# A change to a kernel

A Trainium2 kernel in Tile. Each change is traced through the code before it is run; then its result is given, and at the end why.

## The inputs

From the reference program:

~~~python
kernel_name = 'mk_seq_postln_d2_jaxref_r4_2f2ebc'
~~~

The reference program's inputs, by name, type and shape:

~~~text
L0_attn_x: float32 [8, 512, 256]
L0_attn_past_kv: float32 [16, 16, 16]
L0_attn_W_qkv: float32 [256, 768]
L0_attn_gn_weight: float32 [16]
L0_attn_gn_bias: float32 [16]
L0_ffn_W_fc: float32 [1024, 256]
L0_ffn_ln_w: float32 [1024]
L0_ffn_ln_b: float32 [1024]
L0_ffn_W_proj: float32 [256, 1024]
L1_attn_Wq: float32 [256, 256]
L1_attn_Wk: float32 [256, 256]
L1_attn_Wv: float32 [256, 256]
L1_attn_lambda_params: float32 [4]
L1_attn_g1: float32 [256]
L1_attn_g2: float32 [16]
L1_attn_g3: float32 [256]
L1_attn_W1: float32 [256, 256]
L1_attn_W2: float32 [256, 256]
L1_ffn_w_router: float32 [256, 8]
L1_ffn_wi: float32 [8, 256, 1024]
L1_ffn_wo: float32 [8, 1024, 256]
~~~

## The kernel

This version passes the check below. Parts that the changes do not touch are left out, as marked.

~~~python
import bisect
import heapq
from contextlib import ExitStack
import numpy as np
import concourse.bass as bass
import concourse.tile as tile
from concourse import mybir
from concourse._compat import with_exitstack
F32 = mybir.dt.float32
F32R = mybir.dt.float32r
I32 = mybir.dt.int32
AF = mybir.ActivationFunctionType
ALU = mybir.AluOpType
AX = mybir.AxisListType
PSUM = bass.MemoryType.PSUM
DRAM = bass.MemoryType.DRAM
P = 128
B, S, D = 8, 512, 256
NC = S // P
NK = D // P
H, HD = 16, 16
FF = 1024
NF = FF // P
E = 8
G = 2
NT = B * S // P
CAP = 160
TT = NT // G
TG = TT * P
NE2 = E // 2
NSLOT = NE2 * 3 * P
NJ = NSLOT // P
COLS = [P, P, 2 * CAP - 2 * P]
LN_EPS = 1e-5
RMS_EPS = float(np.finfo(np.float32).eps)
LAMBDA_INIT = 0.8 - 0.6 * float(np.exp(-0.3 * 0))
QK_SCALE = 1.0 / float(np.sqrt(D // 2))
PAST_SCALE = float(H * HD)
KEY_MIN = -87.33654
def _constants():
    gamma = 1.0 - 2.0 ** (-5.0 - np.arange(H, dtype=np.float64))
    i = np.arange(P)
    hp = i // HD
    heads2 = np.stack([hp, hp + 8], 1)
    other = heads2[(i + P // 2) % P]
    begin = np.arange(E) // 2 * 3 * P + np.arange(E) % 2 * CAP
    tabs = {
        "ident": np.eye(P),
        "triu": i[:, None] <= i[None, :],
        "ones": np.ones((P, P)),
        "qdec": gamma[heads2][:, :, None] ** i[None, None, :],
        "qinv": gamma[heads2][:, :, None] ** -i.astype(np.float64)[None, None, :],
        "gdec": gamma[other] ** P,
        "blockg": (hp[:, None] % 4 == hp[None, :64])[:, None, :] * (gamma[other] ** P)[:, :, None],
        "headsel": heads2[:, :, None] == np.arange(H)[None, None, :],
        "parity": np.stack([hp % 2 == 0, hp % 2 == 1], 1),
        "second": np.stack([i % HD >= HD // 2, i % HD < HD // 2], 1),
        "tokmask": (i[:, None] % 8 == i[None, :] % 8) * QK_SCALE,
        "iotam": np.tile(np.arange(E) - E, (P, 1)),
        "base": np.tile((begin + P - 1) / P, (P, 1)),
        "limit": np.tile(begin + P - 1 + CAP, (P, 1)),
        "foursel": (i[:, None] % 32 == np.arange(2 * NJ)[None, :]),
        "iota": np.tile(i, (P, 1)),
        "tokid": np.arange(TT)[None, :] * P + i[:, None] + 1,
    }
    at, n = {}, 0
    for k, v in tabs.items():
        w = v.size // P
        at[k] = (n, n + w)
        n += w
    flat = np.concatenate([np.asarray(v, np.float32).reshape(P, -1) for v in tabs.values()], 1)
    return np.ascontiguousarray(flat), at
@with_exitstack
def tile_layers(ctx: ExitStack, tc: tile.TileContext, ins, out, at):
    nc = tc.nc
    x_d = ins["L0_attn_x"]
    cpool = ctx.enter_context(tc.tile_pool(name="const", bufs=1))
    dram = ctx.enter_context(tc.tile_pool(name="dram", bufs=1, space=DRAM))
    psum = ctx.enter_context(tc.tile_pool(name="psum", bufs=2, space=PSUM))
    def bc(ap, axis, n):
        shape = list(ap.shape)
        return ap.unsqueeze(axis).to_broadcast(shape[:axis] + [n] + shape[axis:])
    first = cpool.tile([P, P], F32, name="cst_ident")
    nc.sync.dma_start(out=first, in_=ins["constants"][:, at["ident"][0] : at["ident"][1]])
    n_const = max(b for _, b in at.values())
    cst = cpool.tile([P, n_const - P], F32, name="cst")
    def table(k, *dims):
        if k == "ident":
            return first
        v = cst[:, at[k][0] - P : at[k][1] - P]
        if len(dims) == 1:
            return v.rearrange("p (a b) -> p a b", a=dims[0])
        return v
# ... lines 94 to 97 left out
    iotam, base, limit = table("iotam"), table("base"), table("limit")
    iota, tokid, second = table("iota"), table("tokid"), table("second")
    mhalf = cpool.tile([P, 1], F32, name="mhalf")
    nc.vector.memset(mhalf, -0.5)
    x3_d = [dram.tile([TG + P, D], F32, name=f"x3_d{g}") for g in range(G)]
    y_d = [dram.tile([TG + P, D], F32, name=f"y_d{g}") for g in range(G)]
    qk_d = [dram.tile([2 * D, S], F32, name=f"qk_d{i}") for i in range(2)]
    v_d = [dram.tile([P, S * D // P], F32, name=f"v_d{i}") for i in range(2)]
    def rows_of(d, b):
        g, r = divmod(b * S, TG)
        return d[g][r : r + S, :].rearrange("(c p) d -> p c d", p=P)
    ACT, DVE, POOL, SP, GELU, EXP, DVS, POOLD = range(8)
    TABLE = 1.3
    OVERLAP = {ACT: 0.1, DVE: 0.08, POOL: 0.03, SP: 0.0}
    HOP, HOP_PE = 0.05, 0.2
    PE_OUT = 0.141
    HELD = 1e9
    LAND = 1.9
    V, A, GP, T = nc.vector, nc.scalar, nc.gpsimd, nc.tensor
    M4, AQ = 4, 10
    NVZ, XH = 2, 2
    HH = 2
    SCM = 8
    XB, TB, EX, B8 = 4, 3, 5, 2
    EW = 3
    class Plan:
# ... lines 124 to 130 left out
        loaded = None
        landed = 0.0
        free = {
            k: [(0.0, i) for i in range(n)] for k, n in dict(
# ... lines 135 to 143 left out
    def claim(tag, n=1):
        got = sorted(Plan.free[tag])
        assert len(got) >= n, tag
        Plan.free[tag] = got[n:]
        Plan.claims.setdefault((Plan.stream, tag), []).extend(got[:n])
        return got[n - 1][0]
    def claimed(tag):
        if not Plan.claims.get((Plan.stream, tag)):
            claim(tag)
        return Plan.claims[Plan.stream, tag].pop(0)
    def slot_tile(pool, tag, shape, name, dtype=F32):
        t, i = claimed(tag)
        new = pool.tile(shape, dtype, tag=f"{tag}_{i}", bufs=1, name=name)
        Plan.slot_of[id(new)] = new, tag, i, t
        return new
    def give(held, t):
        _, tag, i, _ = Plan.slot_of.pop(id(held))
        Plan.free[tag].append((t, i))
    def op(engine, cost, t, fn, *args, use=None, drop=None, bank=None, **kw):
        if engine in (GELU, EXP):
            cost += 0.0 if engine == Plan.loaded else TABLE
            engine, Plan.loaded = ACT, engine
        users = [engine]
        if engine in (DVS, POOL):
            users.append("port")
        engine = users[0] = {DVS: DVE, POOLD: POOL}.get(engine, engine)
        t = max(t + HOP, Plan.flushed)
        if use is not None:
            t = max(t, Plan.slot_of[id(use)][3] + HOP)
        length = max(cost - OVERLAP[engine], 0.05)
        found = False
        while not found:
            found = True
            for user in users:
                for a, b in Plan.busy[user]:
                    if t + length <= a:
                        break
                    if b > t:
                        t, found = b, False
        for user in users:
            bisect.insort(Plan.busy[user], (t, t + length))
            while Plan.busy[user][0][1] < Plan.t - 30.0:
                Plan.busy[user].pop(0)
        Plan.count += 1
        heapq.heappush(Plan.events, (t, Plan.count, lambda: fn(*args, **kw)))
        t += cost
        if drop is not None:
            give(drop, t)
        if bank is not None:
            release(bank, t)
        return t
    def flush(t):
        Plan.flushed = max(t, Plan.flushed)
        while Plan.events and Plan.events[0][0] < t:
            heapq.heappop(Plan.events)[2]()
    def pe(cost):
        start = max(Plan.now, Plan.t)
        if start - Plan.now > 1.5:
            Plan.slow = start + (1.5 if start - Plan.now < 3.0 else 8.0)
        cost += min(max(Plan.slow - start, 0.0) / 2, cost)
        Plan.now = Plan.t = start + cost
        return Plan.now + PE_OUT
    def bank(name):
        i = Plan.banks.index(min(Plan.banks))
        assert Plan.banks[i] < HELD, name
        ps = psum.tile([P, 512], F32, tag=f"bank{i}", bufs=1, name=name)
        Plan.bank_of[id(ps)] = ps, i
        Plan.banks[i] = HELD
        return ps
    def release(ps, t):
        Plan.banks[Plan.bank_of.pop(id(ps))[1]] = t
    def need(t, n=1):
        while True:
            r = max(t + HOP_PE, sorted(Plan.banks)[n - 1] + HOP if n else 0.0)
            yield "pe", r if r < HELD else Plan.t + 0.5
            if not n or sorted(Plan.banks)[n - 1] <= Plan.t + 1e-6:
                return
    def need_scores(t, n):
        yield from need(t, n=n)
        while len(Plan.free["scm"]) < 4:
            yield "pe", Plan.t + 0.3
            yield from need(t, n=n)
    def hold(tag):
        while not Plan.free[tag] or min(Plan.free[tag])[0] > Plan.t:
            yield "pe", max(min(Plan.free[tag], default=(0.0, 0))[0], Plan.t + 0.3)
        claim(tag)
    def hold_later(tag):
        while not Plan.free[tag] or min(Plan.free[tag])[0] > Plan.t:
            yield later(max(min(Plan.free[tag], default=(0.0, 0))[0], Plan.t + 0.3))
        claim(tag)
    def later(t):
        return "other", t
# ... lines 236 to 286 left out
    def power(n):
        return {1: 0.54, 2: 0.68}.get(n, 1.02)
    def rsqrt(dst, src, scale, eps, t, bank=None):
        t = op(
            DVE if bank else DVS, 0.17, t, V.tensor_scalar, dst, src, scale, eps, ALU.mult, ALU.add,
            bank=bank,
        )
        return op(
            POOL, power(dst.shape[-1]), t,
            GP.tensor_tensor, dst, dst, mhalf.to_broadcast(list(dst.shape)), ALU.pow,
        )
    def rsqrt_wide(pool, dst, src, scale, eps):
        shape = list(dst.shape)
        v = pool.tile(shape, F32, tag="nw_v", name="nw_v")
        t = pool.tile(shape, F32, tag="nw_t", name="nw_t")
        nc.vector.tensor_scalar(v, src, scale, eps, ALU.mult, ALU.add)
        nc.vector.tensor_scalar(
            dst.bitcast(I32), v.bitcast(I32), -0.5, float(0x5F3759DF), ALU.mult, ALU.add
        )
        for _ in range(3):
            nc.vector.tensor_tensor(t, dst, dst, ALU.mult)
            nc.vector.scalar_tensor_tensor(t, t, -0.5, v, ALU.mult, ALU.mult)
            nc.vector.scalar_tensor_tensor(dst, t, 1.5, dst, ALU.add, ALU.mult)
    def transposed(dst, src, t, view=lambda ps: ps, cost=0.44, copy=0.59):
        done = 0.0
        for k in range(NK):
            yield from need(t)
            ps = bank("tp")
            for c in range(NC):
                T.transpose(ps[:, c * P : (c + 1) * P], src[:, c, k * P : (k + 1) * P], ident)
            e = op(ACT, copy, pe(cost), A.copy, dst[:, k], view(ps), bank=ps)
            done = max(done, e)
        return done
# ... lines 320 to 324 left out
        def stats(c):
            nc.vector.bn_stats(st[:, c, :], src[:, c, :])
            nc.vector.bn_aggr(mv[:, c, :], st[:, c, :])
        for c in range(NC):
            t = op(DVE, 0.61, ts[c], stats, c, use=ln)
        ready = t = rsqrt(rs, mv[:, :, 1], 1.0, LN_EPS, t)
# ... lines 331 to 352 left out
    NJK = 2 * TT
    chosen = {}
    def choose(b, pool):
        g, t0 = divmod(b * NC, TT)
        if t0 == 0:
            table = pool.tile([P, E * (1 + NJK) + NJK], F32, tag="chosen", bufs=G, name=f"chosen_{g}")
            M = table[:, : E * (1 + NJK)].rearrange("p (e j) -> p e j", e=E)
# ... lines 360 to 366 left out
        def shift():
            nc.vector.tensor_reduce(one, key, AX.X, ALU.max)
            nc.vector.tensor_tensor(key, key, bc(one, 2, E), ALU.subtract)
            nc.vector.tensor_scalar(key, key, KEY_MIN, None, ALU.max)
        def first_choice():
            nc.vector.scalar_tensor_tensor(
                tmp, key, 0.0, bc(iotam, 1, NC), ALU.is_equal, ALU.mult
            )
        def choice(k):
            j0 = 1 + k * TT + t0
            Mk = M[:, :, j0 : j0 + NC].rearrange("p e t -> p t e")
            nc.vector.tensor_reduce(one, tmp, AX.X, ALU.min)
            nc.vector.tensor_tensor(Mk, bc(iotam, 1, NC), bc(one, 2, E), ALU.is_equal)
            if k == 0:
                nc.vector.scalar_tensor_tensor(key2, Mk, -1e4, key, ALU.mult, ALU.add)
                nc.vector.tensor_reduce(two, key2, AX.X, ALU.max)
                nc.vector.tensor_tensor(tmp, key2, bc(two, 2, E), ALU.is_equal)
                nc.vector.tensor_tensor(tmp, tmp, bc(iotam, 1, NC), ALU.mult)
        def norm():
            nc.vector.tensor_reduce(rec, ex, AX.X, ALU.add)
            nc.vector.reciprocal(rec, rec)
            nc.vector.tensor_tensor(ex, ex, bc(rec, 2, E), ALU.mult)
        def gate_of(k):
            j0 = 1 + k * TT + t0
            Mk = M[:, :, j0 : j0 + NC].rearrange("p e t -> p t e")
            nc.vector.tensor_tensor(tmp, Mk, ex, ALU.mult)
            nc.vector.tensor_reduce(gate[:, j0 - 1 : j0 - 1 + NC], tmp, AX.X, ALU.add)
# ... lines 394 to 403 left out
    def route(g, pool):
# ... lines 405 to 407 left out
        N = E * NJK
# ... lines 409 to 415 left out
        def starts():
            nc.gpsimd.memset(start, 1.0)
            nc.gpsimd.memset(start.rearrange("p (e j) -> p e j", e=E)[:, :, 0], 0.0)
# ... lines 419 to 425 left out
        def slots():
            nc.vector.tensor_tensor(f3, p3, bc(limit, 2, NJK), ALU.is_le)
            nc.vector.tensor_tensor(f3, f3, M[:, :, 1:], ALU.mult)
            nc.vector.tensor_tensor(full, full, place, ALU.mult)
        def parts():
            nc.vector.tensor_reduce(slot, full.rearrange("p (e j) -> p j e", e=E), AX.X, ALU.add)
            nc.vector.tensor_copy(ints[:, 0], slot)
            nc.vector.tensor_scalar(ints[:, 1], ints[:, 0], 127, None, ALU.bitwise_and)
            nc.vector.tensor_scalar(ints[:, 0], ints[:, 0], 7, None, ALU.logical_shift_right)
            nc.vector.tensor_copy(hi, ints[:, 0])
            nc.vector.tensor_copy(lo, ints[:, 1])
# ... lines 437 to 457 left out
        def build(r, t):
            return op(
                DVS, 0.69, t, V.tensor_tensor,
                lo_hot[r % 2], bc(iota, 1, 4), bc(lo[:, r * 4 : r * 4 + 4], 2, P), ALU.is_equal,
            )
# ... lines 463 to 485 left out
        gates[g] = cpool.tile([P, NJ], F32, name=f"sgate_{g}")
        srcs[g] = cpool.tile([P, NJ], I32, name=f"srci_{g}")
        def sources():
            nc.vector.tensor_scalar(emp, src, 0.0, float(TG), ALU.is_equal, ALU.mult)
            nc.vector.tensor_scalar(row0, src, 0.0, tokid[:, 0:1], ALU.is_equal, ALU.mult)
            if g == G - 1:
                nc.vector.memset(emp[:, :3], 0.0)
            nc.vector.tensor_tensor(emp, emp, row0, ALU.add)
            nc.vector.scalar_tensor_tensor(srcs[g], src, -1.0, emp, ALU.add, ALU.add)
# ... lines 495 to 502 left out
    with ExitStack() as stages:
        ET = mybir.EngineType
# ... lines 505 to 507 left out
        wts = stages.enter_context(tc.tile_pool(name="wts", bufs=1))
        wk = stages.enter_context(tc.tile_pool(name="wk", bufs=1))
        ffn_stack, ret_stack = ExitStack(), ExitStack()
        fb = ffn_stack.enter_context(tc.tile_pool(name="fb", bufs=1, side="right"))
        ab = ret_stack.enter_context(tc.tile_pool(name="ab", bufs=1))
        wqkv = ab.tile([P, NK, 3 * D], F32, name="wqkv")
        xhs = {}
        HT = S // 2
        def dma(t, out, in_, cost=0.4):
            return op(SP, cost, t, nc.sync.dma_start, out=out, in_=in_) + LAND
        def rows_x(b):
            return x_d[b].rearrange("(c p) d -> p c d", p=P)
        def fetch_half(i):
            b, half = divmod(i, 2)
            xhs[i] = slot_tile(ab, "xh", [P, NC // 2, D], f"xh_{i}")
            return dma(Plan.t, xhs[i], rows_x(b)[:, 2 * half : 2 * half + 2], cost=1.2)
# ... lines 524 to 526 left out
        past = ab.tile([P, 2, HD], F32, name="past")
        dma(0.0, past, ins["L0_attn_past_kv"].rearrange("(m h) d e -> (h d) m e", m=2))
        gn = ab.tile([P, 2, H], F32, name="gn")
        states = [ab.tile([P, 2, 2, 64], F32, name=f"state_{i}") for i in range(2)]
        gnp = ab.tile([P, 2, 2], F32, name="gnp")
        gnt = ab.tile([P, 2, H], F32, name="gnt")
        vzs = [ab.tile([P, 2, H // 2, 48], F32, name=f"vz_{i}") for i in range(NVZ)]
# ... lines 534 to 548 left out
        def prepare_gn():
            for j in range(2):
                nc.vector.tensor_tensor(gnt, bc(gn[:, j, :], 1, 2), headsel, ALU.mult)
                nc.vector.tensor_reduce(gnp[:, j, :], gnt, AX.X, ALU.add)
        op(DVS, 2.0, 10.5, prepare_past)
        op(DVS, 0.85, 40.0, prepare_gn)
        fcT = fb.tile([P, NK, FF], F32R, name="fcT")
        prT = fb.tile([P, NF, D + 2], F32R, name="prT")
        prbias = fb.tile([P, D], F32, name="prbias")
        prsum = fb.tile([P, D], F32, name="prsum")
        lnf = fb.tile([P, 3, NF], F32, name="lnf")
        lnwb = fb.tile([P, 2, NF], F32, name="lnwb")
        def threshold(name, parts, ts):
            tot = fb.tile([P, len(parts)], F32, name=f"{name}_t")
# ... lines 563 to 573 left out
            half = fb.tile([P, 2], F32, name=f"{name}_h")
            def halves():
                nc.vector.tensor_scalar(
                    half[:, 1:2], ps[:, 0:1], 1.0 / (FF * D), 1e-6, ALU.mult, ALU.add
                )
                nc.vector.tensor_scalar(half[:, 0:1], half[:, 1:2], 0.5, None, ALU.mult)
                nc.vector.tensor_scalar(half[:, 1:2], half[:, 1:2], -0.5, None, ALU.mult)
            return half, op(DVE, 0.5, pe(0.5), halves, bank=ps)
        def ternary(qs, ws, half, t):
            ends = []
            for q, w in zip(qs, ws):
                e = op(DVS, 0.36, t, V.tensor_scalar, q, w, half[:, 1:2], None, ALU.is_lt)
                ends.append(op(
                    DVS, 0.64, e, V.scalar_tensor_tensor, q, w, half[:, 0:1], q, ALU.is_gt,
                    ALU.subtract,
                ))
            return ends
        def prepare_ffn():
            big = fb.tile([P, 2, FF * D // P], F32, tag="big", bufs=1, name="prepare")
# ... lines 593 to 601 left out
            def half_row(x, i):
                return x[:, i // 2, i % 2 * 512 : (i % 2 + 1) * 512]
            for i in fours:
                dma(0.0, half_row(w_pr, i), half_row(pr_rows, i))
            def vectors():
                for j, k in enumerate(("L0_ffn_ln_w", "L0_ffn_ln_b")):
                    with nc.allow_non_contiguous_dma(reason="a vector of 1024, once"):
                        nc.sync.dma_start(
                            out=lnwb[:, j, :], in_=ins[k].rearrange("(n p) -> p n", p=P)
                        )
# ... lines 612 to 671 left out
            for j, (to, name) in enumerate(((prsum, "pr_sum"), (prbias, "pr_bias"))):
                acc = bank(name)
                for f in range(NF):
# ... lines 675 to 677 left out
                    )
                e = op(ACT, 0.4, pe(3.5), A.copy, to, acc[:, :D], bank=acc)
                yield from need(0.0)
            t = max(w, e)
# ... lines 682 to 684 left out
        l1T = wts.tile([P, NK, len(l1w), D], F32, name="l1T")
        g1 = wts.tile([P, NK], F32, name="g1")
        g2b = wts.tile([P, D], F32, name="g2b")
        g3b = wts.tile([P, D], F32, name="g3b")
        lamv = wts.tile([P, 1], F32, name="lamv")
        router = wts.tile([P, NK, 32], F32, name="router")
        lamq = wts.tile([P, 1], F32, name="lamq")
        vts = [wts.tile([P, 16 * NC * HD + HD], F32, name=f"vt_{i}") for i in range(2)]
        def prepare_l1():
            for i in range(2):
                op(POOL, 0.1, Plan.t, GP.memset, vts[i][:, 16 * NC * HD :], 0.0)
            zrow = slot_tile(wk, "ex", [P, D], "zrow")
            t = op(DVE, 0.2, Plan.t, V.memset, zrow, 0.0, use=zrow)
# ... lines 698 to 700 left out
            give(zrow, t + 4.0)
            t0 = Plan.t
            def vector():
                with nc.allow_non_contiguous_dma(reason="a vector of 256, once"):
                    nc.sync.dma_start(out=g1, in_=ins["L1_attn_g1"].rearrange("(n p) -> p n", p=P))
            op(SP, 0.0, t0, vector)
            dma(t0, g3b, ins["L1_attn_g3"].partition_broadcast(P))
            g2 = wts.tile([P, HD], F32, name="g2")
            dma(t0, g2, ins["L1_attn_g2"].partition_broadcast(P))
            lp = wts.tile([P, 4], F32, name="lp")
            dma(t0, lp, ins["L1_attn_lambda_params"].partition_broadcast(P))
            le = wts.tile([P, 2], F32, name="le")
            lv = lp.rearrange("p (a b) -> p a b", b=2)
            t = op(POOL, 0.3, t0, GP.memset, router, 0.0)
            dma(
                t, router[:, :, :E], ins["L1_ffn_w_router"].rearrange("(k p) e -> p k e", p=P)
            )
            ready = t0 + 9.0
            op(
                DVE, 0.4, ready, V.tensor_scalar, g2b.rearrange("p (h d) -> p h d", d=HD),
                bc(g2, 1, H), 1.0 - LAMBDA_INIT, None, ALU.mult,
            )
            t = op(DVE, 0.2, ready, V.tensor_tensor, le, lv[:, :, 0], lv[:, :, 1], ALU.mult)
            t = op(EXP, 0.2, t, A.activation, le, le, AF.Exp)
            def lam():
                nc.vector.tensor_tensor(lamv, le[:, 1:2], le[:, 0:1], ALU.subtract)
                nc.vector.tensor_scalar(lamv, lamv, LAMBDA_INIT, None, ALU.subtract)
                nc.vector.scalar_tensor_tensor(
                    lamq, second[:, 0:1], lamv, second[:, 1:2], ALU.mult, ALU.add
                )
            op(DVE, 0.4, t, lam)
            for i, k in enumerate(l1w):
                if i:
                    yield from hold("m4")
                w = slot_tile(wk, "m4", [P, NK, D], f"l1w_{i}")
                dma(Plan.t, w, ins[k].rearrange("(m p) c -> p m c", p=P))
                yield from need(max(Plan.t + 6.0, ready))
                ps = bank("l1_tp")
                for kk in range(NK):
                    for m in range(NK):
                        T.transpose(
                            ps[:, (kk * NK + m) * P : (kk * NK + m + 1) * P],
                            w[:, m, kk * P : (kk + 1) * P], ident,
                        )
                t = pe(0.46)
                give(w, t)
                for kk in range(NK):
                    to, got = l1T[:, kk, i, :], ps[:, kk * D : (kk + 1) * D]
                    last = ps if kk == NK - 1 else None
                    if i < 3:
                        e = op(
                            ACT, 0.45, t, A.activation, to, got, AF.Copy, scale=g1[:, kk : kk + 1],
                            bank=last,
                        )
                    else:
                        e = op(ACT, 0.4, t, A.copy, to, got, bank=last)
            yield later(e)
            return e
        rTs, x1s, zs, x2s, aps = {}, {}, {}, {}, {}
        def load_x(i):
            t = Plan.t + (4.0 if i == 0 else 22.0 if i < 4 else 5.0)
            if i > 0:
                t = max(t, fetch_half(i))
            yield later(t)
            return t
        def chunks(ap):
            return ap.rearrange("p (c t) -> p c t", t=P)
        def masked(name, ps, mask, t):
            got, done = [], t
            for i in range(4):
                sm = slot_tile(wk, "scm", [P, 4, P], f"{name}_{i}")
# ... lines 772 to 784 left out
        def stage_a0(i):
# ... lines 786 to 798 left out
            give(xh, Plan.now)
            q, qd, kT, qb = (
                slot_tile(ab, "aq", [P, 2, HT], f"{n}_{i}") for n in ("q", "qd", "kT", "qb")
            )
            at_vz = claimed("vz")[1]
            vz = vzs[at_vz]
            Plan.slot_of[i, "vz"] = vz, "vz", at_vz, 0.0
            def spread_table(table):
                return bc(table, 2, 2)
            def split_chunks(ap):
                return ap.rearrange("p m (c t) -> p m c t", t=P)
            for which in range(2):
                yield from need(turned)
                ps = bank("qk_ps")
                for m in range(2):
                    for k in range(NK):
                        T.matmul(
                            ps[:, m * HT : (m + 1) * HT],
                            wqkv[:, k, which * D + m * P : which * D + (m + 1) * P],
                            xT[:, k, :], start=(k == 0), stop=(k == NK - 1),
                        )
                pv = ps.rearrange("p (m t) -> p m t", m=2)
                t = pe(1.73)
                if which == 0:
                    e = op(ACT, 0.59, t, A.copy, q, pv, bank=ps)
                    qe = op(
                        POOL, 1.28, e, GP.tensor_tensor, split_chunks(qd), split_chunks(q),
                        spread_table(qdec), ALU.mult,
                    )
                    lower, upper = slice(64), slice(64, P)
                    kept = dma(e, qb[upper], q[upper])
                    qs = max(kept, dma(max(qe, kept - LAND), q[upper], qd[lower]))
                    qs = max(qs, dma(qe, qb[lower], qd[upper]))
                else:
                    ke = op(
                        DVE, 0.68, t, V.tensor_tensor, split_chunks(kT), split_chunks(pv),
                        spread_table(qinv), ALU.mult, bank=ps,
                    )
            yield from need(turned)
# ... lines 838 to 844 left out
            ve = op(
                ACT, 0.6, pe(1.73), A.copy,
                vz.rearrange("p c g (j e) -> p (c g) j e", e=HD)[:, :, 0::2, :],
                ps.rearrange("p (g j e) -> p g j e", j=2, e=HD), bank=ps,
            )
            give(xT, Plan.now)
            halves[i] = q, qd, kT, vz, qb, qs, qe, max(qe, ke), ve
            yield later(max(qe, ke, ve))
            return max(qe, ke, ve)
        def stage_a1(b):
            kd, qz = {}, {}
            def ready(half):
                while 2 * b + half not in halves:
                    yield later(Plan.t + 0.3)
                return halves[2 * b + half]
            def pad_q(c, t):
                qd, at_ = halves[2 * b + c // 2][1], c % 2 * P
                qz[c] = slot_tile(ab, "qz", [P, 2, 2, P], f"qz_{b}_{c}")
                for j in range(2):
                    e = op(
                        ACT, 0.5, t, A.activation, qz[c][:, :, j, :], qd[:, :, at_ : at_ + P],
                        AF.Copy, scale=parity[:, j : j + 1], use=qz[c],
                    )
                return e
            st = wk.tile([P, NC, 6], F32, tag="gn_st", bufs=4, name=f"gn_st_{b}")
# ... lines 870 to 872 left out
            def scores(c, t):
# ... lines 874 to 892 left out
                if c < NC - 1:
                    kd[c] = ab.tile([P, D], F32, tag="kd", bufs=2, name=f"kd_{b}_{c}")
# ... lines 895 to 900 left out
            for c in range(NC):
# ... lines 902 to 918 left out
                for m in range(2):
                    for i, both in enumerate((q, qb)):
# ... lines 921 to 923 left out
                        else:
                            rows = slice(64 * i, 64 * i + 64)
                            lhsT, rhs = states[0][rows, m, i, :], both[rows, m, cs]
                        T.matmul(
# ... lines 928 to 939 left out
                if c < NC - 1:
                    ps = bank("st_ps")
                    for m in range(2):
                        for i in range(2):
                            T.matmul(
                                ps[64 * i : 64 * i + 64, m * 64 : m * 64 + 64],
                                kd[c][:, m * P + 64 * (1 - i) : m * P + 64 * (2 - i)],
                                vz[:, c % 2].rearrange("p g (j e) -> p g j e", e=HD)[
                                    :, m * 4 + 2 * (1 - i) : m * 4 + 2 * (2 - i), 0::2, :
                                ],
                                start=True, stop=True,
                            )
                t = pe(1.85 if c < NC - 1 else 1.5)
                for sm in scm:
                    give(sm, t)
                e1 = op(
                    ACT, 0.37, t, A.copy, q[:, :, cs], acc[:, :D].rearrange("p (m t) -> p m t", m=2)
                )
                e2 = op(DVE, 0.42, t, V.bn_stats, st[:, c, :], acc[:, :D])
                release(acc, max(e1, e2))
                done = padded
                if c < NC - 1:
                    new = states[(c + 1) % 2]
                    at_ps = ps[:, :P].rearrange("p (m e) -> p m e", m=2)
                    if c == 0:
                        for i in range(2):
                            rows = slice(64 * i, 64 * i + 64)
                            e = op(
                                DVE, 0.3, t, V.tensor_tensor, new[rows, :, 1 - i, :], at_ps[rows],
                                blockg[rows], ALU.mult, bank=ps if i == 1 else None,
                            )
                    else:
                        fresh = ab.tile([P, 2, 64], F32, tag="fresh", bufs=2, name=f"fresh_{b}_{c}")
                        e = op(
                            DVE, 0.3, t, V.tensor_tensor, fresh, at_ps, blockg, ALU.mult, bank=ps
                        )
                        def decayed(new=new, old=state[0], fresh=fresh):
                            for m in range(2):
                                for i in range(2):
                                    rows = slice(64 * i, 64 * i + 64)
                                    made = nc.vector.scalar_tensor_tensor(
                                        new[rows, m, 1 - i, :], old[rows, m, 1 - i, :],
                                        gdec[rows, m : m + 1], fresh[rows, m, :], ALU.mult, ALU.add,
                                    )
                            return made
                        e = op(DVS, 0.7, e, decayed)
                    state = new, e
                if c % 2 == 1:
                    give(qd, t)
                    give(kT, t)
                    give(qb, t)
                    Plan.free["vz"].append((t, Plan.slot_of.pop((2 * b + c // 2, "vz"))[2]))
            done = max(e1, e2)
# ... lines 993 to 995 left out
        def stage_a2(b):
            rT, st, ready = rTs.pop(b)
            yield from hold("x")
            x_sb = slot_tile(wk, "x", [P, NC, D], f"x_{b}")
            landed = dma(Plan.t, x_sb, rows_x(b), cost=2.4) + 0.5
            mv = wk.tile([P, 2], F32, tag="gn_mv", name=f"gn_mv_{b}")
            gs = wk.tile([P, 3], F32, tag="gn_s", name=f"gn_s_{b}")
            t = op(DVE, 0.26, ready, V.bn_aggr, mv, st)
            yield from need(t)
            ps = bank("gn_ps")
            T.matmul(ps[:, 0:1], ones, mv[:, 0:1], start=True, stop=True)
            def spread():
                nc.vector.tensor_tensor(gs[:, 1:2], mv[:, 0:1], gs[:, 0:1], ALU.add)
                nc.vector.scalar_tensor_tensor(
                    gs[:, 1:2], gs[:, 1:2], gs[:, 1:2], mv[:, 1:2], ALU.mult, ALU.add
                )
# ... lines 1012 to 1020 left out
            ga = wk.tile([P, 2, 2], F32, tag="gn_a", name=f"gn_a_{b}")
            def affine():
                nc.vector.tensor_scalar(ga[:, 0, :], gnp[:, 0, :], gs[:, 2:3], None, ALU.mult)
                nc.vector.scalar_tensor_tensor(
                    ga[:, 1, :], ga[:, 0, :], gs[:, 0:1], gnp[:, 1, :], ALU.mult, ALU.add
                )
# ... lines 1027 to 1062 left out
        def stage_b(b):
            x1 = x1s.pop(b)
            st = wk.tile([P, 3, NC], F32, tag="f_st", bufs=2, name=f"f_st_{b}")
            ends = []
            for half in range(2):
# ... lines 1068 to 1087 left out
                hs = fb.tile([P, 2, NF, HT], F32R, tag="big", bufs=1, name=f"fT_{b}_{half}")
                sq = fb.tile([P, HT], F32, tag="fsq", bufs=1, name=f"fsq_{b}_{half}")
# ... lines 1090 to 1161 left out
                def spread(nmu=nmu, var=var, rs=rs, ps=ps):
                    nc.vector.tensor_tensor(rs, nmu, nmu, ALU.mult)
                    nc.vector.scalar_tensor_tensor(
                        var, ps[:, :2], 1.0 / FF, rs, ALU.mult, ALU.subtract
                    )
                    nc.vector.tensor_scalar(var, var, 0.0, LN_EPS, ALU.max, ALU.add)
# ... lines 1168 to 1182 left out
        def stage_bn(b):
# ... lines 1184 to 1186 left out
            rs1 = wk.tile([P, NC], F32, tag="rms1", bufs=2, name=f"rms1_{b}")
            def squares():
                nc.vector.tensor_tensor(rs1, rs, rs, ALU.mult)
                nc.vector.tensor_tensor(rs1, rs1, mv[:, :, 1], ALU.mult)
# ... lines 1191 to 1197 left out
        def stage_c1(b):
# ... lines 1199 to 1201 left out
            for c in range(NC):
# ... lines 1203 to 1205 left out
                )
            ready = yield from transposed(
                x2T.rearrange("p k (a t b) -> p k a b t", t=8, b=2), x2n, t,
                lambda ps: ps.rearrange("p (a b t) -> p a b t", b=2, t=8), copy=0.64,
            )
            ends = []
            for which in (1, 0):
                for m in range(NK):
                    yield from need(ready)
                    ps = bank("qk_ps")
                    for k in range(NK):
                        T.matmul(
                            ps, l1T[:, k, which, m * P : (m + 1) * P], x2T[:, k, :],
                            start=(k == 0), stop=(k == NK - 1),
                        )
                    ex, qk = (slot_tile(wk, "ex", [P, S], f"{n}_{b}_{which}_{m}") for n in ("ex", "qk"))
                    t = pe(1.73)
                    e1 = op(ACT, 0.6, t, A.activation, ex, ps, AF.Relu, scale=-1.0, use=ex)
                    e2 = op(ACT, 0.6, t, A.activation, qk, ps, AF.Relu, use=qk)
                    release(ps, max(e1, e2))
                    e1 = op(EXP, 0.63, e1, A.activation, ex, ex, AF.Exp, scale=-1.0)
                    t = op(
                        DVS, 0.69, max(e1, e2), V.scalar_tensor_tensor, qk, ex, -1.0, qk, ALU.add,
                        ALU.add, drop=ex,
                    )
                    if which == 0:
                        t = op(ACT, 0.72, t, A.activation, qk, qk, AF.Copy, scale=lamq)
                    t = dma(
                        t, qk_d[b % 2][which * D + m * P : which * D + (m + 1) * P, :], qk, cost=1.2
                    )
                    give(qk, t)
                    ends.append(t)
            v = x2n.rearrange("p c d -> p (c d)").rearrange("p (h g d) -> p g h d", h=H, g=4)
            for half in range(2):
                yield from need(ready)
                ps = bank("v_ps")
                for g in range(2):
                    at_ = slice(half * S // 2 + g, (half + 1) * S // 2, 2)
                    for k in range(NK):
                        T.matmul(
# ... lines 1246 to 1248 left out
                t = op(
                    ACT, 0.65, pe(1.73), A.copy, v[:, 2 * half : 2 * half + 2],
                    ps.rearrange("p (g h d) -> p g h d", g=2, d=HD), bank=ps,
                )
            v = x2n.rearrange("p c d -> p (c d)").rearrange("p (h n) -> p h n", h=H)
            to = v_d[b % 2].rearrange("(h t) (q n) -> t q h n", t=8, q=16)
            e = max(dma(t, to[i], v[i::8], cost=0.4) for i in range(8))
            ends.append(e)
            give(x2n, e)
            give(x2T, Plan.now)
            written[b] = max(ends)
            yield later(max(ends))
            return max(ends)
        def stage_hd(b):
            heads[b] = []
            at_vt = claimed("vt")[1]
            vt = vts[at_vt]
            Plan.slot_of[b, "vt"] = vt, "vt", at_vt, 0.0
            kT = qk_d[b % 2][D:].rearrange("(h d) (c r a u) -> c r a d h u", d=HD, r=4, a=2, u=16)
            qT = qk_d[b % 2][:D].rearrange("(h d) (c r u) -> c r d h u", d=HD, r=4, u=32)
            for c in range(NC):
                if c > 0:
                    yield from hold_later("hh")
                hh = slot_tile(wk, "hh", [P, 4 * D], f"hh_{b}_{c}")
                kh = hh[:, : 2 * D].rearrange("p (a h u) -> p a h u", a=2, u=16)
                qh = hh[:, 2 * D :].rearrange("p (h u) -> p h u", u=32)
                t = Plan.t
                for r in range(4):
                    rows = slice(32 * r, 32 * r + HD)
                    for a in range(2):
                        t = max(t, dma(Plan.t, kh[rows, a], kT[c, r, a], cost=0.3))
                    t = max(t, dma(Plan.t, qh[rows], qT[c, r], cost=0.3))
                heads[b].append((hh, t))
                if c == 0:
                    vts_of[b] = vt, dma(t - LAND, vt[:, : 16 * NC * HD], v_d[b % 2], cost=1.5)
            yield later(Plan.t)
            return Plan.t
        def stage_ca(b):
            ap = slot_tile(wk, "b8", [P, NC, H, 32], f"ap_{b}")
            def scores(c):
                while b not in heads or len(heads[b]) <= c:
                    yield later(Plan.t + 0.3)
                hh, landed = heads[b][c]
                yield from need_scores(landed, 4)
                sc = [bank(f"hs_{b}_{c}_{r}") for r in range(4)]
                qh = hh[:, 2 * D :].rearrange("p (h u) -> p h u", u=32)
                for g in range(4):
                    a, z = divmod(g, 2)
                    for r in range(4):
                        rows = slice(32 * r, 32 * r + HD)
                        T.matmul(
                            sc[r][:, g * P : (g + 1) * P], hh[rows, a * D + z : (a + 1) * D : 2],
                            qh[rows, :, 16 * a + z : 16 * a + 16 : 2], start=True, stop=True,
                        )
                t = pe(1.17)
                give(hh, t)
                return masked(f"hm_{b}_{c}", sc, tokmask, t)
            def values(c, scm, t):
                while b not in vts_of:
                    yield later(Plan.t + 0.3)
                vt, landed = vts_of[b]
                yield from need(max(t, landed))
                acc = bank("at_ps")
# ... lines 1312 to 1344 left out
        def stage_c2(b):
# ... lines 1346 to 1350 left out
            hs = wk.tile([P, NC * H], F32, tag="hs", name=f"hs_{b}")
            ss = wk.tile([P, NC * H], F32, tag="hss", name=f"hss_{b}")
# ... lines 1353 to 1361 left out
            rs = wk.tile([P, NC], F32, tag="rms3_ss", name="rms3_ss")
# ... lines 1363 to 1432 left out
            logits[b] = wk.tile([P, NC, E], F32, tag="logits", bufs=B, name=f"logits_{b}")
# ... lines 1434 to 1442 left out
        def open_experts(k):
            (ret_stack, ffn_stack)[k].close()
            pools[k] = stages.enter_context(
                tc.tile_pool(name=f"mo{k}", bufs=1, side=("left", "right")[k], reuse_waits="tile")
            )
            yield later(Plan.t)
            return Plan.t
# ... lines 1450 to 1452 left out
        def load_expert(i):
# ... lines 1454 to 1467 left out
            else:
                k = claimed("w")[1]
                pool = pools[0 if k < 2 else 1]
                wi = pool.tile([P, NK, FF], F32, tag=f"wi{k}", bufs=1, name=f"wi_{i}")
                landed = dma(t, wi, ins["L1_ffn_wi"][e].rearrange("(k p) f -> p k f", p=P), cost=5.0)
                wo = pool.tile([P, NF, D], F32, tag=f"wo{k}", bufs=1, name=f"wo_{i}")
# ... lines 1474 to 1613 left out
        def meet():
            g = G - 1
            token = pools[0].tile([P, 3], F32, tag="tail_token", name="tail_token")
            row = pools[0].tile([P, 3], I32, tag="tail_row", name="tail_row")
            def rows():
                nc.vector.tensor_copy(token, srcs[g][:, :3])
                nc.vector.tensor_scalar(row, srcs[g][:, :3], g * TG, None, ALU.add)
# ... lines 1621 to 1667 left out
        def finish_last():
            y, (_, row) = tail["y"], tail["same"]
            written = []
            between = pools[0].tile([P, 1], F32, tag="tail_gap", name="tail_gap")
            rows = out.rearrange("b s d -> (b s) d")
            st = pools[0].tile([P, 3, 6], F32, tag="tail_st", name="tail_st")
            mv = pools[0].tile([P, 3, 2], F32, tag="tail_mv", name="tail_mv")
            rs = pools[0].tile([P, 3], F32, tag="tail_rs", name="tail_rs")
            zs = [y[:n, j, :] for j, n in enumerate(COLS)]
            def stats(j, n):
                nc.vector.bn_stats(st[:n, j], zs[j])
                nc.vector.bn_aggr(mv[:n, j], st[:n, j])
                return nc.vector.tensor_scalar(
                    rs[:n, j : j + 1], mv[:n, j, 1:2], 1.0, LN_EPS, ALU.mult, ALU.add
                )
            def put(j, n):
# ... lines 1684 to 1688 left out
                for store in stored:
                    tc.add_manual_dep(
# ... lines 1691 to 1733 left out
            def store():
                stored.append(
                    nc.sync.dma_start(out=out[b].rearrange("(c p) d -> p c d", p=P), in_=z)
                )
# ... lines 1738 to 1742 left out
        def after(*keys):
            return [k for k in keys if k[1] >= 0 and (k[0] != "p" or k[1] < 2)]
# ... lines 1745 to 1838 left out
        def due(key):
            if key[0] == "a0":
                return lead["a0"] + key[1] / 2
            return lead[key[0]] + key[1] if key[0] in lead else last[key[0]]
        interleave(list(streams.values()), due)
_INS = [
# ... lines 1845 to 1850 left out
def kernel(**inputs):
# ... lines 1852 to 1854 left out
    constants, at = _constants()
    arrays, ins = {}, {}
    for name, a in [(n, inputs[n]) for n in _INS] + [("constants", constants)]:
        a = np.ascontiguousarray(a)
        arrays[f"in_{name}"] = a
        ins[name] = nc.dram_tensor(
            f"in_{name}", a.shape, mybir.dt.from_np(a.dtype), kind="ExternalInput"
        ).ap()
    out = nc.dram_tensor("out_0", (B, S, D), F32, kind="ExternalOutput").ap()
# ... lines 1864 to 1868 left out
~~~

## The check

Each version is built for the chip and then run in the instruction-level simulator with its race detector on. The run must end, and the outputs must be finite and agree with the reference within bounds. A version can fail by a data race, a semaphore race, a deadlock, NaN or inf, wrong values, a read of memory that it has not written, or a refusal by the build. The simulator fills memory that was never written with NaN and refuses most reads of bytes that still belong to an earlier tile. Tile gives a tile its slot at its first write; tiles of one tag take their slots in the order in which the code first writes them, while other ready work may be reordered; a deadlock over slots is found when the kernel is built. The race detector takes semaphore waits and drains, with what follows from them, as order. Queue order serves between TensorE's matmuls and transposes, except in the row-tile case below; on another engine it does not order a compute instruction's write after an earlier compute instruction's read, whatever the distance. It also counts as data races, when nothing orders them, two engines on one PSUM bank and 32-partition quadrant, reads included; two matmuls from different row tiles of one tiling mode into one bank and quadrant; and two Pool instructions in which different Q7 cores both read or both write the same 16 partitions, the cores being counted from each operand's start partition. A wait on an engine's compute instruction covers its earlier compute instructions. Most reads of SBUF or PSUM bytes last written under another tensor's name are refused, padding included.

## Change 1, to the kernel above

~~~diff
--- before.py
+++ after.py
@@ -54,7 +54,7 @@
         "blockg": (hp[:, None] % 4 == hp[None, :64])[:, None, :] * (gamma[other] ** P)[:, :, None],
         "headsel": heads2[:, :, None] == np.arange(H)[None, None, :],
         "parity": np.stack([hp % 2 == 0, hp % 2 == 1], 1),
-        "second": np.stack([i % HD >= HD // 2, i % HD < HD // 2], 1),
+        "second": np.stack([i >= P // 2, i < P // 2], 1),
         "tokmask": (i[:, None] % 8 == i[None, :] % 8) * QK_SCALE,
         "iotam": np.tile(np.arange(E) - E, (P, 1)),
         "base": np.tile((begin + P - 1) / P, (P, 1)),
@@ -101,7 +101,8 @@
     nc.vector.memset(mhalf, -0.5)
     x3_d = [dram.tile([TG + P, D], F32, name=f"x3_d{g}") for g in range(G)]
     y_d = [dram.tile([TG + P, D], F32, name=f"y_d{g}") for g in range(G)]
-    qk_d = [dram.tile([2 * D, S], F32, name=f"qk_d{i}") for i in range(2)]
+    q_d = [dram.tile([2 * D, S], F32, name=f"q_d{i}") for i in range(2)]
+    k_d = [dram.tile([2 * D, S], F32, name=f"k_d{i}") for i in range(2)]
     v_d = [dram.tile([P, S * D // P], F32, name=f"v_d{i}") for i in range(2)]
     def rows_of(d, b):
         g, r = divmod(b * S, TG)
@@ -704,18 +705,22 @@
                 with nc.allow_non_contiguous_dma(reason="a vector of 256, once"):
                     nc.sync.dma_start(out=g1, in_=ins["L1_attn_g1"].rearrange("(n p) -> p n", p=P))
             op(SP, 0.0, t0, vector)
-            dma(t0, g3b, ins["L1_attn_g3"].partition_broadcast(P))
+            ready = dma(t0, g3b, ins["L1_attn_g3"].partition_broadcast(P))
             g2 = wts.tile([P, HD], F32, name="g2")
-            dma(t0, g2, ins["L1_attn_g2"].partition_broadcast(P))
+            ready = max(ready, dma(t0, g2, ins["L1_attn_g2"].partition_broadcast(P)))
             lp = wts.tile([P, 4], F32, name="lp")
-            dma(t0, lp, ins["L1_attn_lambda_params"].partition_broadcast(P))
+            ready = max(ready, dma(t0, lp, ins["L1_attn_lambda_params"].partition_broadcast(P)))
             le = wts.tile([P, 2], F32, name="le")
             lv = lp.rearrange("p (a b) -> p a b", b=2)
             t = op(POOL, 0.3, t0, GP.memset, router, 0.0)
             dma(
                 t, router[:, :, :E], ins["L1_ffn_w_router"].rearrange("(k p) e -> p k e", p=P)
             )
-            ready = t0 + 9.0
+            ready = max(ready, t0 + 9.0)
+            filler = ins["constants"].rearrange("p n -> (p n)")[: S * D]
+            for to, n in ((q_d[0], 32), (k_d[0], 64), (q_d[1], 32), (k_d[1], 64)):
+                to = to.rearrange("y n -> (y n)").rearrange("(x w n) -> w x n", x=n, w=2)
+                dma(ready, to[1], filler.rearrange("(x n) -> x n", x=n), cost=3.0)
             op(
                 DVE, 0.4, ready, V.tensor_scalar, g2b.rearrange("p (h d) -> p h d", d=HD),
                 bc(g2, 1, H), 1.0 - LAMBDA_INIT, None, ALU.mult,
@@ -733,8 +738,8 @@
                 if i:
                     yield from hold("m4")
                 w = slot_tile(wk, "m4", [P, NK, D], f"l1w_{i}")
-                dma(Plan.t, w, ins[k].rearrange("(m p) c -> p m c", p=P))
-                yield from need(max(Plan.t + 6.0, ready))
+                landed = dma(Plan.t, w, ins[k].rearrange("(m p) c -> p m c", p=P), cost=1.3)
+                yield from need(max(landed, Plan.t + 6.0, ready))
                 ps = bank("l1_tp")
                 for kk in range(NK):
                     for m in range(NK):
@@ -746,6 +751,9 @@
                 give(w, t)
                 for kk in range(NK):
                     to, got = l1T[:, kk, i, :], ps[:, kk * D : (kk + 1) * D]
+                    if i < 2:
+                        to = to.rearrange("p (m d h) -> p m h d", m=2, d=HD)
+                        got = got.rearrange("p (m h d) -> p m h d", m=2, d=HD)
                     last = ps if kk == NK - 1 else None
                     if i < 3:
                         e = op(
@@ -826,9 +834,9 @@
                         spread_table(qdec), ALU.mult,
                     )
                     lower, upper = slice(64), slice(64, P)
-                    kept = dma(e, qb[upper], q[upper])
-                    qs = max(kept, dma(max(qe, kept - LAND), q[upper], qd[lower]))
-                    qs = max(qs, dma(qe, qb[lower], qd[upper]))
+                    kept = dma(e, qb[upper], q[upper], cost=0.5)
+                    qs = max(kept, dma(max(qe, kept - LAND), q[upper], qd[lower], cost=0.5))
+                    qs = max(qs, dma(qe, qb[lower], qd[upper], cost=0.5))
                 else:
                     ke = op(
                         DVE, 0.68, t, V.tensor_tensor, split_chunks(kT), split_chunks(pv),
@@ -949,7 +957,7 @@
                                 ],
                                 start=True, stop=True,
                             )
-                t = pe(1.85 if c < NC - 1 else 1.5)
+                t = pe(1.95 if c < NC - 1 else 1.55)
                 for sm in scm:
                     give(sm, t)
                 e1 = op(
@@ -982,7 +990,7 @@
                                         gdec[rows, m : m + 1], fresh[rows, m, :], ALU.mult, ALU.add,
                                     )
                             return made
-                        e = op(DVS, 0.7, e, decayed)
+                        e = op(DVS, 1.18, e, decayed)
                     state = new, e
                 if c % 2 == 1:
                     give(qd, t)
@@ -1230,9 +1238,17 @@
                     )
                     if which == 0:
                         t = op(ACT, 0.72, t, A.activation, qk, qk, AF.Copy, scale=lamq)
-                    t = dma(
-                        t, qk_d[b % 2][which * D + m * P : which * D + (m + 1) * P, :], qk, cost=1.2
-                    )
+                    if which == 0:
+                        to = q_d[b % 2].rearrange("y n -> (y n)").rearrange(
+                            "(m x p u) -> m p x u", m=2, x=16, u=32
+                        )
+                        t = dma(t, to[m, :P], qk.rearrange("p (x u) -> p x u", u=32), cost=2.0)
+                    else:
+                        to = k_d[b % 2].rearrange("y n -> (y n)").rearrange(
+                            "(a m x p u) -> a m p x u", a=2, m=2, x=16, u=16
+                        )
+                        got = qk.rearrange("p (x a u) -> a p x u", a=2, u=16)
+                        t = max(dma(t, to[a, m, :P], got[a], cost=2.0) for a in range(2))
                     give(qk, t)
                     ends.append(t)
             v = x2n.rearrange("p c d -> p (c d)").rearrange("p (h g d) -> p g h d", h=H, g=4)
@@ -1252,7 +1268,7 @@
                 )
             v = x2n.rearrange("p c d -> p (c d)").rearrange("p (h n) -> p h n", h=H)
             to = v_d[b % 2].rearrange("(h t) (q n) -> t q h n", t=8, q=16)
-            e = max(dma(t, to[i], v[i::8], cost=0.4) for i in range(8))
+            e = max(dma(t, to[i], v[i::8], cost=0.62) for i in range(8))
             ends.append(e)
             give(x2n, e)
             give(x2T, Plan.now)
@@ -1264,20 +1280,16 @@
             at_vt = claimed("vt")[1]
             vt = vts[at_vt]
             Plan.slot_of[b, "vt"] = vt, "vt", at_vt, 0.0
-            kT = qk_d[b % 2][D:].rearrange("(h d) (c r a u) -> c r a d h u", d=HD, r=4, a=2, u=16)
-            qT = qk_d[b % 2][:D].rearrange("(h d) (c r u) -> c r d h u", d=HD, r=4, u=32)
+            kT = k_d[b % 2].rearrange("y n -> (y n)").rearrange("(w c y n) -> c y w n", w=4, y=P, n=P)
+            qT = q_d[b % 2].rearrange("y n -> (y n)").rearrange("(m c y n) -> c y m n", m=2, y=P, n=D)
             for c in range(NC):
                 if c > 0:
                     yield from hold_later("hh")
                 hh = slot_tile(wk, "hh", [P, 4 * D], f"hh_{b}_{c}")
-                kh = hh[:, : 2 * D].rearrange("p (a h u) -> p a h u", a=2, u=16)
-                qh = hh[:, 2 * D :].rearrange("p (h u) -> p h u", u=32)
-                t = Plan.t
-                for r in range(4):
-                    rows = slice(32 * r, 32 * r + HD)
-                    for a in range(2):
-                        t = max(t, dma(Plan.t, kh[rows, a], kT[c, r, a], cost=0.3))
-                    t = max(t, dma(Plan.t, qh[rows], qT[c, r], cost=0.3))
+                t = dma(Plan.t, hh[:, : 2 * D].rearrange("p (w n) -> p w n", w=4), kT[c], cost=0.9)
+                t = max(
+                    t, dma(Plan.t, hh[:, 2 * D :].rearrange("p (m n) -> p m n", m=2), qT[c], cost=0.8)
+                )
                 heads[b].append((hh, t))
                 if c == 0:
                     vts_of[b] = vt, dma(t - LAND, vt[:, : 16 * NC * HD], v_d[b % 2], cost=1.5)
~~~

### Trace

1. Hunks in order.
- H1: the table `second` changes from `i % HD >= HD // 2` to `i >= P // 2`; it feeds `lamq`.
- H2: `qk_d` becomes `q_d` and `k_d`, each two DRAM tiles [512, 512], 262144 elements.
- H3: `ready` takes the landing estimates; four DRAM-to-DRAM `filler` DMAs from `constants` go into `q_d[0]`, `k_d[0]`, `q_d[1]`, `k_d[1]`.
- H4: `landed` enters `need`; planning only.
- H5: for `i < 2` the ACT copy from `l1_tp` into `l1T` permutes columns, (m h d) to (m d h).
- H6, H7, H8, H10: cost constants only.
- H9: the stores of `qk` go into new views of `q_d` and `k_d`.
- H11: `hh` is loaded by two 128-partition DMAs per chunk instead of twelve 16-partition ones.

2. Source of the filler. Is `[: S * D]`, 131072 elements, inside `constants`? Widths per partition: ident, triu, ones 384; qdec, qinv 512; gdec 2; blockg 128; headsel 32; parity, second 4; tokmask 128; iotam, base, limit 24; foursel 24; iota 128; tokid 16. The sum is 1382, and 1382 × 128 = 176896, above 131072. The input is whole and finite, so the read is in bounds.

3. Bytes the filler covers. In `"(x w n) -> w x n", x=n, w=2` with x = 32, the inner n is 262144 / 64 = 4096. `to[1]` for q covers flat [8192j + 4096, 8192j + 8192), j = 0..31. For k, x = 64 gives n = 2048, covering [4096j + 2048, 4096j + 4096). Source shapes [32, 4096] and [64, 2048] match, with contiguous rows of 16 KiB and 8 KiB. Both dtypes are fp32, so no cast falls on the SP queue.

4. Store of q. `"(m x p u) -> m p x u", m=2, x=16, u=32` gives p = 262144 / 1024 = 256. The flat index is 131072m + 8192x + 32p + u. With `to[m, :P]`, p < 128 writes [8192j, 8192j + 4096), j = 16m + x. First block: 0..4095; last, j = 31: 253952..258047. This is the exact complement of the filler. The shape [128, 16, 32] equals that of `qk` viewed `p (x u)`.

5. Store of k. p = 262144 / (2·2·16·16) = 256; the flat index is 131072a + 65536m + 4096x + 16p + u. With p < 128 it writes the first 2048 of each 4096 block, and the filler holds the second 2048. `got[a]` comes from `"p (x a u) -> a p x u"` and is indexed on a, leaving p as dim 0 with shape [128, 16, 16]. Descriptors: 128 × 16 runs over 16 engines, 128 each, far below the limit of 65,535 per engine in the Trainium skill, page "DMA: Bandwidth & Descriptors". `give(qk, t)` uses the later of the two DMAs, and both are traced readers of the tile.

6. Meaning of p after H5. A block of 128 output features was h·16 + d for 8 heads; it is now d·8 + h, since `to` is laid (m d h) with h = 256 / 32 = 8. Both views are [128, 2, 8, 16], three free dims, ACT reading PSUM and writing fp32 SBUF. All 256 columns are still written. Slices `which` 0 and 1 of `l1T` are read in `stage_c1` as `l1T[:, k, which, m * P : (m + 1) * P]`, so a partition of `qk` is p = 8d + h'. The list `l1w` is left out; the printed `which in (1, 0)` makes slices 0 and 1 the q and k weights. The scale `g1[:, kk : kk + 1]` is per input partition and is untouched by a column permutation.

7. `lamq`. The old condition was d ≥ 8 with p = 16h + d. Now d ≥ 8 means p = 8d + h' ≥ 64, which is `i >= P // 2`. `lamq = second0 · lamv + second1` therefore scales the same features. The only printed reader of `second` is `lam`.

8. Load of q. `"(m c y n) -> c y m n", m=2, y=P, n=D` gives c = 262144 / (2·128·256) = 4. The flat index is 131072m + 32768c + 256y + n. Equating with step 4 and x = 4c + r: 256y + n = 8192r + 32(8d + h') + u, so y = 32r + d and n = 32h' + u. Checks: c = 0, r = 0, d = 0 lands on y = 0; c = 2, r = 1, d = 9 on y = 41; c = 3, r = 3, d = 15 on y = 111. The column in `hh[:, 2 * D :]` is 256m + 32h' + u = 32h + u with h = 8m + h', which is `qh` as `p (h u)`, u = 32. The token is 32x + u = 128c + 32r + u, as in the old `(c r u)`.

9. Load of k. w = 4, y = 128, n = 128 give c = 4; the flat index is 65536w + 16384c + 128y + n with w = 2a + m. Then 128y + n = 4096r + 16(8d + h') + u, so y = 32r + d and n = 16h' + u. The column is 256a + 128m + 16h' + u = 256a + 16h + u, the old `(a h u)` layout that `hh[rows, a * D + z : (a + 1) * D : 2]` reads. The token is 32x + 16a + u, the old `(c r a u)`. The values at the matmul operands are unchanged.

10. Does a load read unwritten DRAM? Rows y = 32r + 16..32r + 31 correspond to p ≥ 128: for q offsets 4096..8191 of each block, for k 2048..4095. Steps 3 to 5 show the filler writes exactly these, under the same tile names, for both parities. The filler is finite, and `rows = slice(32 * r, 32 * r + HD)` keeps it out of the score matmuls.

11. Order of filler against loads. Queue order gives no completion order, so the dependency must come from the traced write preceding the traced read. The filler is pushed in `prepare_l1` at about `ready`, before the `l1w` loop, and events are emitted in time order. Each weight step then waits on `need(max(landed, Plan.t + 6.0, ready))`. `stage_hd(0)` loads what `stage_c1(0)` stored, which needs `l1T`, whose copies come after those waits. The loads are thus traced many time units after the four fillers, which take 3.0 each on SP, and Tile draws the read-after-write wait on the DRAM tile. Filler and stores are disjoint in bytes.

12. Reuse of the DRAM tiles by b and b + 2. The stream dependencies are left out (lines 1745 to 1838). The printed code keeps the index `b % 2`, and `written[b] = max(ends)` still includes every new store's end. The loads are pushed at `Plan.t` as before, so the relative trace positions keep their sources.

13. Waits removed with the old loop: only per-row landing estimates, replaced by the `max` of two. The new DMAs write `hh`, so they follow the earlier tile of the tag through its release, after the score matmuls.

14. Cost changes move the emission order and slot choice. An in-place case is `q[upper]` overwritten after `kept`: its time `max(qe, kept - LAND)` is at least the end of the first DMA's cost, so the trace order read-then-write holds with cost 0.5. SBUF and PSUM sizes do not grow.

15. Weighing. No fault was found: layouts agree, the filler is the exact complement of the stores, and `second` follows the permutation. The riskiest new access is the whole-tile load `kT[c]` / `qT[c]` over padding rows, closed by `dma(ready, to[1], filler.rearrange(...))`. A residual risk lies in the shifted schedule acting on code left out. The forecast is a pass.

Verdict before the run: it passes the check (chance of passing: 80 in 100).

### Result

The version passed the check.

## Why change 1 passed

A near version produced NaN or inf:

~~~text
NonfiniteError: k_d0_74 has 32768 nan elements, 50%
~~~

From that version to this one:

~~~diff
--- before.py
+++ after.py
@@ -706,9 +706,9 @@
                     nc.sync.dma_start(out=g1, in_=ins["L1_attn_g1"].rearrange("(n p) -> p n", p=P))
             op(SP, 0.0, t0, vector)
-            dma(t0, g3b, ins["L1_attn_g3"].partition_broadcast(P))
+            ready = dma(t0, g3b, ins["L1_attn_g3"].partition_broadcast(P))
             g2 = wts.tile([P, HD], F32, name="g2")
-            dma(t0, g2, ins["L1_attn_g2"].partition_broadcast(P))
+            ready = max(ready, dma(t0, g2, ins["L1_attn_g2"].partition_broadcast(P)))
             lp = wts.tile([P, 4], F32, name="lp")
-            dma(t0, lp, ins["L1_attn_lambda_params"].partition_broadcast(P))
+            ready = max(ready, dma(t0, lp, ins["L1_attn_lambda_params"].partition_broadcast(P)))
             le = wts.tile([P, 2], F32, name="le")
             lv = lp.rearrange("p (a b) -> p a b", b=2)
@@ -717,5 +717,9 @@
                 t, router[:, :, :E], ins["L1_ffn_w_router"].rearrange("(k p) e -> p k e", p=P)
             )
-            ready = t0 + 9.0
+            ready = max(ready, t0 + 9.0)
+            filler = ins["constants"].rearrange("p n -> (p n)")[: S * D]
+            for to, n in ((q_d[0], 32), (k_d[0], 64), (q_d[1], 32), (k_d[1], 64)):
+                to = to.rearrange("y n -> (y n)").rearrange("(x w n) -> w x n", x=n, w=2)
+                dma(ready, to[1], filler.rearrange("(x n) -> x n", x=n), cost=3.0)
             op(
                 DVE, 0.4, ready, V.tensor_scalar, g2b.rearrange("p (h d) -> p h d", d=HD),
@@ -735,6 +739,6 @@
                     yield from hold("m4")
                 w = slot_tile(wk, "m4", [P, NK, D], f"l1w_{i}")
-                dma(Plan.t, w, ins[k].rearrange("(m p) c -> p m c", p=P))
-                yield from need(max(Plan.t + 6.0, ready))
+                landed = dma(Plan.t, w, ins[k].rearrange("(m p) c -> p m c", p=P), cost=1.3)
+                yield from need(max(landed, Plan.t + 6.0, ready))
                 ps = bank("l1_tp")
                 for kk in range(NK):
~~~

The weak place is the new whole-tile load in `stage_hd`: `kT[c]` and `qT[c]` fill all 128 partitions of `hh`, while the stores write only `to[a, m, :P]` and `to[m, :P]`, with p < 128 of 256. In `k_d` that is the first 2048 elements of each 4096 block, which become rows 32r..32r + 15. Rows 32r + 16..32r + 31 come from bytes that no store writes.

The line that holds it is `dma(ready, to[1], filler.rearrange("(x n) -> x n", x=n), cost=3.0)`. It writes the second half of every block (64 × 2048 for k, 32 × 4096 for q) with finite constants, in both parities.

The near version lacks this loop. One `kT[c]` load moves 128 × 4 × 128 = 65536 elements, and its 64 padding rows hold 64 × 512 = 32768, which is the message's "32768 nan elements, 50%" in `k_d0_74`. The message names the tile only; the instruction is likely the first `kT[c]` load.

The rule comes from the check and the message: never-written memory holds NaN, and here the run stops when a load reads it. The printed matmuls read only `slice(32 * r, 32 * r + HD)`, so the padding likely would not reach an output on a chip; not run.

The trace in hindsight. The forecast was right. Step 10 decided it, resting on steps 3 to 5, which showed the filler to be the exact complement of the stores; step 15 named that load and the filler line. Steps 11, 12 and 14 rested on left-out lines: `interleave` and the stream dependencies fix when the filler and the loads are traced, so "many time units after" was an estimate. Step 6 inferred the order of `l1w`, which is left out. The pass settles these doubts for the simulator: filler before loads, reuse by `b % 2`, the shifted schedule, and the permutation with `second`.

To carry over. When several narrow DMA loads are merged into one 128-partition load from a padded DRAM tile, map the load's flat indices against the stores and check that some write, under the same tile name and traced earlier, covers the padding. The simulator stopped on NaN there although the printed matmuls never read those rows.
